# A change to a kernel

A Trainium2 kernel in raw Bass. Each change is traced through the code before it is run; then its result is given, and at the end why.

## The inputs

From the reference program:

~~~python
kernel_name = 'mk_gnn_preln_d1_gnn_r32_4bff94'
_drawn_inputs = setup_inputs
def setup_inputs(seed: int=0):
    np.random.seed(seed)
    _w = jnp.asarray
    def _rec_inputs():
        import jax
        import jax.numpy as jnp
        _gk = jax.random.key(seed)
        x = -1.686e-05 + 1 * jax.random.normal(jax.random.fold_in(_gk, 1), (3125, 160), jnp.float32)
        _s = jax.random.randint(jax.random.fold_in(_gk, 2), (25000,), 0, 3125, jnp.int32)
        _d = jax.random.randint(jax.random.fold_in(_gk, 3), (25000,), 0, 3125, jnp.int32)
        _loop = jnp.arange(3125, dtype=jnp.int32)
        src = jnp.concatenate([_s, _d, _loop])
        dst = jnp.concatenate([_d, _s, _loop])
        _o = jnp.argsort(dst, stable=True)
        src = src[_o]
        dst = dst[_o]
        edge_attr_4 = -0.000107899 + 1.00008 * jax.random.normal(jax.random.fold_in(_gk, 11), (53125, 4), jnp.float32)
        edge_attr_8 = jax.random.uniform(jax.random.fold_in(_gk, 12), (53125, 8), jnp.float32, 0.0, 1)
        return (x, src, dst, edge_attr_4, edge_attr_8)
    x, src, dst, edge_attr_4, edge_attr_8 = _rec_inputs()
    def _L0_gnn_setup():
        import jax, jax.numpy as jnp
        import numpy as np
        N = 50000
        E = 25000
        MUL0 = 64
        MUL1 = 32
        NB = 8
        HID = 64
        WNUM = MUL0 + MUL0 + MUL1 + MUL1
        D_IN = MUL0 + 3 * MUL1
        AVG_DEG = E / N
        key = jax.random.key(seed)
        ks = jax.random.split(key, 16)
        p = lambda i, s: jax.random.normal(ks[i], s, jnp.float32)
        return {'node_features': p(0, (N, D_IN)), 'edge_sh': p(1, (E, 4)), 'edge_embed': jax.random.uniform(ks[2], (E, NB), jnp.float32), 'W1_s': p(3, (MUL0, MUL0)), 'W1_v': p(4, (MUL1, MUL1)), 'fc_w1': p(5, (NB, HID)), 'fc_b1': jnp.zeros((HID,), jnp.float32), 'fc_w2': p(6, (HID, WNUM)) * 0.1, 'fc_b2': jnp.zeros((WNUM,), jnp.float32), 'W2_s': p(7, (96, 96)), 'W2_v': p(8, (96, MUL1)), 'Wsc_s': p(9, (MUL0, 96)), 'Wsc_v': p(10, (MUL1, MUL1)), 'edge_index': jax.random.randint(ks[11], (2, E), 0, N)}
    _L0_gnn_all = _L0_gnn_setup()
    _L0_gnn_in = {k: v for k, v in _L0_gnn_all.items() if k in ('W1_s', 'W1_v', 'fc_w1', 'fc_b1', 'fc_w2', 'fc_b2', 'W2_s', 'W2_v', 'Wsc_s', 'Wsc_v')}
    del _L0_gnn_all
    return {'x': x, 'src': src, 'dst': dst, 'edge_attr_4': edge_attr_4, 'edge_attr_8': edge_attr_8, 'L0_gnn_W1_s': _L0_gnn_in['W1_s'], 'L0_gnn_W1_v': _L0_gnn_in['W1_v'], 'L0_gnn_fc_w1': _L0_gnn_in['fc_w1'], 'L0_gnn_fc_b1': _L0_gnn_in['fc_b1'], 'L0_gnn_fc_w2': _L0_gnn_in['fc_w2'], 'L0_gnn_fc_b2': _L0_gnn_in['fc_b2'], 'L0_gnn_W2_s': _L0_gnn_in['W2_s'], 'L0_gnn_W2_v': _L0_gnn_in['W2_v'], 'L0_gnn_Wsc_s': _L0_gnn_in['Wsc_s'], 'L0_gnn_Wsc_v': _L0_gnn_in['Wsc_v']}
def setup_inputs(seed=0):
    import zlib
    import numpy as np
    out = dict(_drawn_inputs(seed))
    spreads = {'L0_gnn_fc_b1': (0.0, 0.1), 'L0_gnn_fc_b2': (0.0, 0.1)}
    factors = {}
    for name, (base, spread) in spreads.items():
        noise = np.random.default_rng([zlib.crc32(name.encode()), seed]).standard_normal(out[name].shape)
        drawn = base * np.exp(spread * noise) if base else spread * noise
        out[name] = jnp.asarray(drawn.astype(out[name].dtype))
    for name, factor in factors.items():
        out[name] = (out[name] * factor).astype(out[name].dtype)
    return out
~~~

## The kernel

This version passes the check below. Parts that the changes do not touch are left out, as marked.

~~~python
from contextlib import ExitStack
import concourse.bass as bass
from concourse import mybir
F32 = mybir.dt.float32
I32 = mybir.dt.int32
ALU = mybir.AluOpType
ACT = mybir.ActivationFunctionType
AX = mybir.AxisListType
N = 3125
E = 53125
D = 160
S0, V0, NC = 64, 32, 3
VD = V0 * NC
NB, HID, WN = 8, 64, 192
TE = 128
QT = 4
NQ = -(-E // (TE * QT))
NT = NQ * QT
EP = NT * TE
SLOTS = 4
NI = NQ // SLOTS
WIN = 12
AC = 4
NTN = 125
NN = N // NTN
WIDE = 112
G = 5
NG = NN // G
LEAD = 3
EPS = 1e-5
DVE_CLEAR = 8192
WARM_NODES = 17
PC = 320
RAW_FROM, RAW_TO = 1, NI - 1
NR = RAW_TO - RAW_FROM
RG = 6
HEAD_RAW = 2
assert NR % RG == 0
NS, ROWS = 6, 32
SLOW_FROM = NI - NS
NA, ACT_ROWS = 3, 18
ACT_FROM = NI - NA
LAST = E - (NT - 1) * TE
FETCHED = [((SLOW_FROM + m) * SLOTS + 1) * QT + QT - 1 for m in range(NS)] + [
# ... lines 45 to 47 left out
def build(nc, x, src_raw, src_t, src_q, dst_t, dst_q, sh_t, emb_t, w1s, w1v, fc1, fb1, fc2, fb2, w2s, w2v, wscs, wscv, out):
    ctx = ExitStack()
    with ctx:
        def sb(name, shape, dt=F32):
            return ctx.enter_context(nc.sbuf_tensor(name, shape, dt))
        def sem(name):
            return ctx.enter_context(nc.semaphore(name))
# ... lines 55 to 64 left out
        fc1_sb = sb("fc1_sb", [128, 2 * HID])
        emb = sb("emb", [128, SLOTS, 2 * TE])
# ... lines 67 to 69 left out
        hid = sb("hid", [128, 2, 2, TE])
# ... lines 71 to 75 left out
        M = sb("M", [128, QT, WIN])
        S = sb("S", [128, 2, QT, WIN, 4])
# ... lines 78 to 81 left out
        ps = ctx.enter_context(nc.psum_tensor("ps", [128, 8, 512], F32))
# ... lines 83 to 94 left out
        table = nc.dram_tensor("table", [N, D], F32, kind="Internal").ap()
# ... lines 96 to 98 left out
        def vec(ap):
            return ap.rearrange("p (m c) -> p c m", c=NC)
        tmp = ctx.enter_context(ExitStack())
        def sbt(name, shape, dt=F32):
            return tmp.enter_context(nc.sbuf_tensor(name, shape, dt))
# ... lines 104 to 146 left out
        TABLE_IN = 32 * len(stores)
        def hT_ps(t):
            return ps[0:VD, t % 4, 0:2 * NTN].rearrange("p (a n) -> p a n", a=2)
        def prod_ps(t):
            return ps[0:NTN, 4 + (t // 2) % 3, 256 * (t % 2):256 * (t % 2) + S0 + 128]
        minb_ps, most_ps = ps[:, 7, 0:NT], ps[0:1, 3, 0:NQ]
        def pair_ps(k):
            return ps[0:NTN, 4 + k % 3, :].rearrange("p (t d) -> p t d", d=256)[:, :, 0:D]
        def node_sp(sp):
            sp.dma_start(raw_i[:, :], src_raw).then_inc(s_rawi, 16)
            for g in range(NG):
                for lo, hi in ((0, WIDE), (WIDE, NTN)):
                    sp.dma_start(x_sb[lo:hi, g * G:g * G + G, :], xv[lo:hi, g * G:g * G + G, :]).then_inc(s_x[g], 16)
            sp.dma_start(src_sb[:, :], src_t).then_inc(s_src, 16)
            sp.dma_start(dq[:, :, :], dst_q).then_inc(s_dq, 16)
            sp.dma_start(dst_sb[:, :], dst_t).then_inc(s_idx, 16)
            for m, t in enumerate(FETCHED):
                sp.dma_start(slow_i[:, m * TE:m * TE + TE], src_q[t:t + 1, :]).then_inc(s_slow, 16)
            sp.dma_start(sh_sb[:, :, :], sh_t).then_inc(s_idx, 16)
            sp.wait_ge(s_oz, 1)
            for dst, w in other_loads:
                sp.dma_start(dst, w).then_inc(s_wo, 16)
            for t0, t1, pairs in stores:
                sp.wait_ge(s_sb, pairs)
                for lo, hi in ((0, WIDE), (WIDE, NTN)):
                    sp.dma_start(tablev[lo:hi, t0:t1, :], prod[lo:hi, t0:t1, :]).then_inc(s_tabw, 16)
            sp.wait_ge(s_spread, 1)
        def node_pool(pool):
            nc.gpsimd.memset(ident[:, :], 0.0).then_inc(s_ident, 1)
            pool.wait_ge(s_ident, 1)
            nc.gpsimd.affine_select(out=ident[:, :], in_=ident[:, :], compare_op=ALU.not_equal, fill=1.0, base=0,
                                    pattern=[[-1, 128]], channel_multiplier=1).then_inc(s_ident, 1)
            nc.gpsimd.iota(qrow[:, :], pattern=[[0, 1]], base=0, channel_multiplier=NTN,
                           allow_small_or_imprecise_dtypes=True).then_inc(s_iota, 1)
            nc.gpsimd.memset(fc1_sb[:, :], 0.0)
            nc.gpsimd.memset(fc2_sb[:, :, :], 0.0)
# ... lines 183 to 185 left out
            nc.gpsimd.iota(iota[:, :], pattern=[[1, WIN]], base=0, channel_multiplier=0,
                           allow_small_or_imprecise_dtypes=True).then_inc(s_iota, 1)
            pool.wait_ge(s_rawi, 16)
            for r in range(NR):
                nc.gpsimd.indirect_dma_start(
                    raw[:, r, :], None, x,
                    bass.IndirectOffsetOnAxis(ap=raw_i[:, r:r + 1], axis=0)).then_inc(s_raw[r // RG], 16)
            pool.wait_ge(s_src, 16)
            pool.wait_ge(s_spread, 1)
        def node_act(act):
            for dst, w in node_loads:
# ... lines 197 to 207 left out
            def h_columns(t):
                act.wait_ge(s_hT, t + 1)
                nc.scalar.activation(hT[:, t, :, :], hT_ps(t), ACT.Relu).then_inc(s_hTsb, 1)
            def products(k):
                t1 = min(2 * k + 2, NN)
                act.wait_ge(s_prod, t1)
                nc.scalar.copy(prod[:, 2 * k:t1, :], pair_ps(k)[:, 0:t1 - 2 * k, :]).then_inc(s_sb, 1)
            def clear(lo, hi):
                nc.scalar.copy(agg[:, lo:hi], zero[:, 0:1].broadcast_to([128, hi - lo])).then_inc(s_cact, 1)
            def std(g):
                act.wait_ge(s_stat, g + 1)
                sl = slice(g * G, g * G + G)
                nc.scalar.activation(rstd[:, sl], meanvar[:, sl, 1], ACT.Sqrt, bias=eps[0:NTN, 0:1]).then_inc(s_std, 1)
            def raw_std(g):
                act.wait_ge(s_rmv, g + 1)
                sl = slice(g * RG, g * RG + RG)
                nc.scalar.activation(raw_rstd[:, sl], raw_mv[:, sl, 1], ACT.Sqrt, bias=eps[:, 0:1]).then_inc(s_rstd2, 1)
# ... lines 225 to 238 left out
        def node_dve(dve):
            chain = [0]
            def link(ins):
                chain[0] += 1
                ins.then_inc(s_dve, 1)
                dve.wait_ge(s_dve, chain[0])
            def tile_stats(g):
                dve.wait_ge(s_x[g], 32)
                for t in range(g * G, g * G + G):
                    nc.vector.bn_stats(stats[:, t, :], x_sb[:, t, :]).then_inc(s_tstat, 1)
            def mean_and_variance(g):
                dve.wait_ge(s_tstat, g * G + G)
                for t in range(g * G, g * G + G):
                    ins = nc.vector.bn_aggr(meanvar[:, t, :], stats[:, t, :])
                ins.then_inc(s_stat, 1)
            def scale_and_bias(g):
                sl = slice(g * G, g * G + G)
                dve.wait_ge(s_std, g + 1)
                link(nc.vector.reciprocal(rstd[:, sl], rstd[:, sl]))
                nc.vector.scalar_tensor_tensor(nmr[:, sl], meanvar[:, sl, 0], -1.0, rstd[:, sl],
                                               ALU.mult, ALU.mult).then_inc(s_rstd, 1)
                dve.wait_ge(s_rstd, g + 1)
            def normalised(g):
                for t in range(g * G, g * G + G):
                    nc.vector.tensor_scalar(z_sb[:, t, :], x_sb[:, t, :], rstd[:, t:t + 1], nmr[:, t:t + 1],
                                            ALU.mult, ALU.add).then_inc(s_z, 1)
# ... lines 265 to 278 left out
            def output_weights():
                dve.wait_ge(s_wo, 16 * len(other_loads))
                dve.wait_ge(s_wn, 16 * len(node_loads))
                nc.vector.tensor_tensor(w_own[:, :, :], w_v_in[:, 1, :].unsqueeze(1).broadcast_to([VD, NC, V0]),
                                        own_c[:, :].unsqueeze(2).broadcast_to([VD, NC, V0]), ALU.mult)
                for ap, k in ((wo_v[:, :], c), (wo_s[0:96, :], c), (wo_s[96:128, :], c * 3.0 ** -0.5)):
                    nc.vector.tensor_scalar_mul(ap, ap, k)
            def raw_moments(g):
                dve.wait_ge(s_raw[g], 16 * RG)
                for r in range(g * RG, g * RG + RG):
                    nc.vector.bn_stats(raw_stats[:, r, :], raw[:, r, :]).then_inc(s_rstat, 1)
                dve.wait_ge(s_rstat, g * RG + RG)
                for r in range(g * RG, g * RG + RG):
                    ins = nc.vector.bn_aggr(raw_mv[:, r, :], raw_stats[:, r, :])
                ins.then_inc(s_rmv, 1)
            def raw_scale(g):
                sl = slice(g * RG, g * RG + RG)
                dve.wait_ge(s_rstd2, g + 1)
                nc.vector.reciprocal(raw_rstd[:, sl], raw_rstd[:, sl])
                nc.vector.tensor_copy(raw_mean[:, sl], raw_mv[:, sl, 0]).then_inc(s_rinv, 1)
            def windows():
                dve.wait_ge(s_idx, 32)
                dve.wait_ge(s_minb, 1)
                nc.vector.scalar_tensor_tensor(dstrel[:, 0:NT], dst_sb[:, :], float(WIN), minb_ps,
                                               ALU.add, ALU.subtract)
                nc.vector.tensor_scalar_add(base[:, :], minb_ps[0:1, :], -float(WIN)).then_inc(s_base, 1)
            def passes_needed():
                dve.wait_ge(s_row, 1)
                link(nc.vector.tensor_reduce(widest[:, :], most_ps, AX.X, ALU.max))
                nc.vector.tensor_scalar_add(widest_i[:, :], widest[:, :], 1.0).then_inc(s_spread, 1)
                dve.wait_ge(s_base, 1)
                dve.wait_ge(s_spread, 1)
            nc.vector.memset(zero[:, :], 0.0).then_inc(s_zero, 1)
            nc.vector.memset(eps[:, :], EPS).then_inc(s_zero, 1)
            nc.vector.memset(ps[64:96, 0:4, 0:2 * NTN], 0.0)
            nc.vector.memset(ps[64:96, 0, 2 * TE:3 * TE], 0.0).then_inc(s_pz, 1)
            nc.vector.memset(ones[:, :], 1.0).then_inc(s_ones, 1)
            nc.vector.memset(w_s[S0:VD, :], 0.0)
# ... lines 317 to 343 left out
        def node_pe(pe):
# ... lines 345 to 348 left out
            for t in range(NN + 2):
# ... lines 350 to 356 left out
                if t >= 2:
# ... lines 358 to 364 left out
                    nc.tensor.matmul(prod_ps(u)[:, S0:S0 + 128], hT[:, u, 1, :], w_tab[:, :],
                                     start=True, stop=True).then_inc(s_prod, 1)
            pe.wait_ge(s_ones, 1)
            pe.wait_ge(s_mm, 1)
            nc.tensor.matmul(minb_ps, ones[:, :], diag.rearrange("p q t -> p (q t)"),
                             start=True, stop=True).then_inc(s_minb, 1)
            nc.tensor.transpose(most_ps, most[:, :], ident[0:NQ, 0:NQ]).then_inc(s_row, 1)
            pe.wait_ge(s_hTsb, NN)
            pe.wait_ge(s_sb, (NN + 1) // 2)
# ... lines 374 to 377 left out
        P = sb("P", [128, 2, QT, PC])
        hr = sb("hr", [128, D])
        hrT = sb("hrT", [VD, 2, TE])
        aggT = sb("aggT", [128, AC, NTN])
        hTt = sb("hTt", [VD, 2, NTN])
# ... lines 383 to 388 left out
        p_slow = [sem(f"p_slow{m}") for m in range(len(FETCHED))]
        p_hidps, p_hid, p_w, p_prod, p_S, p_out, p_agg, p_win = (
            sem("p_" + n) for n in ("hidps", "hid", "w", "prod", "S", "out", "agg", "win"))
        p_rstat, p_rmv, p_rstd, p_rinv, p_rsub, p_rh = (
            sem("p_" + n) for n in ("rstat", "rmv", "rstd", "rinv", "rsub", "rh"))
        p_prime, p_seed, p_M = (sem("p_" + n) for n in ("prime", "seed", "M"))
        n_cols, n_ps, n_act, n_xh, n_xlast, n_gate, n_res, n_out = (
            sem("n_" + n) for n in ("cols", "ps", "act", "xh", "xlast", "gate", "res", "out"))
        pass_sems = p_emb + p_gath + p_last + p_slow + [p_rstat, p_rmv, p_rstd, p_rinv, p_rsub, p_rh, p_prime, p_seed, p_M, p_hidps, p_hid, p_w, p_prod, p_S, p_out, p_agg, p_win,
                                      n_cols, n_ps, n_act, n_xh, n_xlast, n_gate, n_res, n_out]
        hid_ps = ps[:, 0, 0:2 * TE]
        rawT_ps = ps[0:VD, 0, 2 * TE:4 * TE].rearrange("p (a n) -> p a n", a=2)
        raw_ps = ps[:, 0, 2 * TE:2 * TE + D]
        def landed(i, u):
            whole = (i + 1) * (16 * QT)
            if u == 1 and isinstance(i, int) and i >= SLOW_FROM:
                return whole - 16 * (i - SLOW_FROM + 1)
            if u == 2 and isinstance(i, int) and i >= ACT_FROM:
                return whole - 16 * (i - ACT_FROM + 1)
            if u < SLOTS - 1 or isinstance(i, int) and i < RAW_FROM:
                return whole
            return i * (16 * QT - 16) + 16 * (QT + RAW_FROM - 1)
        def w_ps(u):
            return ps[:, 2 + 2 * (u % 2):4 + 2 * (u % 2), :].rearrange("p b (j w) -> p (b j) w", j=2)
        def out_ps(q):
            bank = 0 if isinstance(q, int) and q == NQ - 2 else 6
            return ps[:, bank, 0:QT * WIN * AC].rearrange("p (j n c) -> p j n c", j=QT, c=AC)
        def last_ps(j):
            lo = WIN * AC * (j % 2) * (j < 2)
            return ps[:, (2, 2, 3, 6)[j], lo:lo + WIN * AC].rearrange("p (n c) -> p n c", c=AC)
        o_ps = [ps[0:NTN, 7, 0:WN], ps[0:NTN, 7, 0:WN], ps[0:NTN, 1, 0:WN]]
        def of(t):
            return 0 if not isinstance(t, int) or t < NN - 2 else t - (NN - 3)
        node_sp(nc.sync)
        node_pool(nc.gpsimd)
        node_act(nc.scalar)
        node_dve(nc.vector)
        node_pe(nc.tensor)
        end = nc.values_load(widest_i[0:1, 0:1], min_val=1, max_val=N + WIN,
                             skip_runtime_bounds_check_because="dst lies in [0, N)")
        def passes():
            with nc.Block() as block:
                @block.sync
                def _(sp):
                    def embeddings(i, u):
                        q = i * SLOTS + u
                        if i > 0:
                            sp.wait_ge(p_hidps, q - SLOTS + 2)
                        sp.dma_start(emb[0:2 * NB, u:u + 2, :], emb_t[:, q * 2 * TE:(q + 2) * 2 * TE].rearrange(
                            "p (u e) -> p u e", u=2)).then_inc(p_emb[u // 2], 16)
                    def store(t):
                        sp.wait_ge(n_res, t + 1)
                        sp.dma_start(out[bass.ds(t * NTN, NTN), :], res[of(t)][:, :]).then_inc(n_out, 16)
                    def fetch(m, p, r):
                        sp.dma_start(slow[p:p + 1, m, :], table[bass.ds(r, 1), :]).then_inc(p_slow[m], 16)
                    def indices(n0, n1):
                        return nc.values_load_multi_w_load_instructions(
                            slow_i[0:1, n0:n1], engines=[mybir.EngineType.SP], min_val=0, max_val=N - 1,
                            skip_runtime_bounds_check_because="src lies in [0, N)")[1]
                    for i in range(NI):
                        n0 = ROWS * (i - 1)
                        n1 = min(n0 + ROWS, NS * TE)
                        for u in range(SLOTS):
# ... lines 452 to 456 left out
                            if 0 <= n0 < n1:
                                if u == 0:
                                    idx = indices(n0, n1)
                                for n in range(n0 + ROWS * u // SLOTS, min(n0 + ROWS * (u + 1) // SLOTS, n1)):
                                    fetch(n // TE, n % TE, idx[n - n0])
                            if i == NI - 2 and u == 0:
                                m = NS + NA
                                for p, r in enumerate(indices(m * TE, m * TE + LAST)):
                                    fetch(m, p, r)
                            if i > LEAD and u == SLOTS - 1:
                                store(i - LEAD - 1)
                    store(NN - 3)
                    store(NN - 2)
                    sp.wait_ge(n_res, NN)
                    sp.dma_start(out[N - NTN:N - NTN + WIDE, :], res[2][0:WIDE, :]).then_inc(n_out, 16)
                    sp.wait_ge(n_out, 16 * NN + 16)
                @block.gpsimd
                def _(pool):
                    pool.wait_ge(s_tabw, TABLE_IN)
                    for q in range(NQ):
                        u = q % SLOTS
                        if q >= SLOTS:
                            pool.wait_ge(p_prod, q - SLOTS + 1)
                            pool.wait_ge(p_w, q - 1)
                        raw_tile = u == SLOTS - 1 and q // SLOTS >= RAW_FROM
                        slow_tile = u == 1 and q // SLOTS >= SLOW_FROM or u == 2 and q // SLOTS >= ACT_FROM
                        for j in range(QT - raw_tile - slow_tile):
                            t = q * QT + j
                            arrived = p_gath[u] if q < NQ - 1 else p_last[j]
                            nc.gpsimd.indirect_dma_start(
                                gath[:, u, j, :], None, table,
                                bass.IndirectOffsetOnAxis(ap=src_sb[:, t:t + 1], axis=0)).then_inc(arrived, 16)
                    for u in range(SLOTS):
                        pool.wait_ge(p_gath[u], landed(NI - 1 - u // (SLOTS - 1), u))
                    for j in range(QT - 1):
                        pool.wait_ge(p_last[j], 16)
                @block.scalar
                def _(act):
                    def node_columns(t, added):
                        act.wait_ge(p_agg, added)
                        if not (isinstance(t, int) and t == 0):
                            act.wait_ge(n_ps, t)
                        nc.scalar.copy(aggT[:, :, :], agg[:, bass.ds(t * (NTN * AC), NTN * AC)].rearrange(
                            "p (n c) -> p c n", c=AC))
                        nc.scalar.copy(hTt.rearrange("p a n -> p (a n)"),
                                       hT_flat[:, bass.ds(t * (2 * NTN), 2 * NTN)]).then_inc(n_cols, 1)
                    def node_tile(t):
                        k = of(t)
                        act.wait_ge(n_ps, t + 1)
                        if not (isinstance(t, int) and (t == 0 or k)):
                            act.wait_ge(n_out, t * 16)
                        nc.scalar.activation(gates[k][:, :], o_ps[k][:, S0:96], ACT.Silu)
                        nc.scalar.activation(res[k][:, 0:S0], o_ps[k][:, 0:S0], ACT.Silu).then_inc(n_act, 1)
                    def step(i, u, tile=None):
                        q = i * SLOTS + u
                        act.wait_ge(p_hidps, q + 1)
                        if not (isinstance(i, int) and q < 2):
                            act.wait_ge(p_w, q - 1)
                        ins = nc.scalar.activation(hid[:, u % 2, :, :].rearrange("p g e -> p (g e)"), hid_ps, ACT.Silu,
                                                   bias=fb1_sb[:, 0:1])
                        if i >= SLOW_FROM and u == 0:
                            act.wait_ge(p_slow[i - SLOW_FROM], 16 * TE)
                            act.wait_ge(p_prod, q - 2)
                            ins = nc.scalar.copy(gath[:, 1, QT - 1, :], slow[:, i - SLOW_FROM, :])
                        if i >= ACT_FROM and u == 1:
                            act.wait_ge(p_slow[NS + i - ACT_FROM], 16 * TE)
                            act.wait_ge(p_prod, q - 2)
                            ins = nc.scalar.copy(gath[:, 2, QT - 1, :], slow[:, NS + i - ACT_FROM, :])
                        if i >= RAW_TO and u == 2:
                            act.wait_ge(p_slow[NS + NA], 16 * LAST)
                            act.wait_ge(p_prod, q - 2)
                            ins = nc.scalar.copy(gath[:, SLOTS - 1, QT - 1, :], slow[:, NS + NA, :])
                        with_raw = RAW_FROM <= i < RAW_TO
                        if with_raw and u == 1:
                            ins = nc.scalar.copy(hrT[:, :, :], rawT_ps)
                        if with_raw and u == 2:
                            act.wait_ge(p_prod, q - 2)
                            ins = nc.scalar.copy(gath[:, SLOTS - 1, QT - 1, :], raw_ps)
                        ins.then_inc(p_hid, 1)
                        if isinstance(i, int) and i == 0 and u < 2:
                            act.wait_ge(p_prime, 2 * u + 2)
                        else:
                            act.wait_ge(p_prod, q - 1)
                        nc.scalar.copy(w_ps(u)[:, :, 0:WN],
                                       fb2_sb[:, :].unsqueeze(1).broadcast_to([128, QT, WN])).then_inc(p_seed, 1)
                        if tile is not None and u == 0:
                            node_columns(tile, q * QT - 2 * QT)
                        if tile is not None and u == 1:
                            node_tile(tile)
                        if 1 <= i:
                            fetch_rows(i, u)
# ... lines 548 to 563 left out
                    def raw_std(g):
                        act.wait_ge(p_rmv, g - HEAD_RAW + 1)
                        sl = slice(g * RG, g * RG + RG)
                        nc.scalar.activation(raw_rstd[:, sl], raw_mv[:, sl, 1], ACT.Sqrt,
                                             bias=eps[:, 0:1]).then_inc(p_rstd, 1)
# ... lines 569 to 583 left out
                def _(dve):
# ... lines 585 to 587 left out
                    dve.wait_ge(p_win, 1)
                    nc.vector.tensor_scalar_mul(base_i[:, :], base[:, :], float(AC)).then_inc(p_win, 1)
                    dve.wait_ge(p_win, 2)
                    def matches(q):
                        t = q * QT
                        if not (isinstance(q, int) and q == 0):
                            dve.wait_ge(p_S, q)
                        nc.vector.tensor_tensor(M[:, :, :], iota[:, :].unsqueeze(1).broadcast_to([128, QT, WIN]),
                                                dstrel[:, bass.ds(t, QT)].unsqueeze(2).broadcast_to([128, QT, WIN]),
                                                ALU.is_equal).then_inc(p_M, 1)
                    def selectors(q, u):
                        dve.wait_ge(p_M, q + 1)
                        nc.vector.tensor_tensor(
                            S[:, u % 2, :, :, :], M[:, :, :].unsqueeze(3).broadcast_to([128, QT, WIN, 4]),
                            sh_sb[:, bass.ds(q * QT, QT), :].unsqueeze(2).broadcast_to([128, QT, WIN, 4]),
                            ALU.mult).then_inc(p_S, 1)
                    def products(i, q, u):
                        dve.wait_ge(p_gath[u], landed(i, u))
                        dve.wait_ge(p_w, q + 1)
                        w, g, pu = w_ps(u), gath[:, u, :, :], P[:, u % 2, :, :]
                        nc.vector.tensor_tensor(pu[:, :, 0:128].rearrange("p j (a m) -> p j a m", a=2),
                                                w[:, :, 0:128].rearrange("p j (a m) -> p j a m", a=2),
                                                g[:, :, 0:S0].unsqueeze(2).broadcast_to([128, QT, 2, S0]), ALU.mult)
                        for a in range(2):
                            lo = 128 + V0 * a
                            ins = nc.vector.tensor_tensor(
                                pu[:, :, 128:PC].rearrange("p j (c a m) -> p j c a m", c=NC, a=2)[:, :, :, a, :],
                                w[:, :, lo:lo + V0].unsqueeze(2).broadcast_to([128, QT, NC, V0]),
                                g[:, :, S0:D].rearrange("p j (c m) -> p j c m", c=NC), ALU.mult)
                        ins.then_inc(p_prod, 1)
                    def last_products(j):
                        u = SLOTS - 1
                        if j < QT - 1:
                            dve.wait_ge(p_last[j], 16)
                        dve.wait_ge(p_w, NQ)
                        w, g, pj = w_ps(u)[:, j, :], gath[:, u, j, :], P[:, u % 2, j, :]
                        nc.vector.tensor_tensor(
# ... lines 625 to 627 left out
                        nc.vector.tensor_tensor(
                            pj[:, 128:PC].rearrange("p (c a m) -> p c a m", c=NC, a=2),
                            w[:, 128:WN].rearrange("p (a m) -> p a m", a=2).unsqueeze(1).broadcast_to([128, NC, 2, V0]),
                            g[:, S0:D].rearrange("p (c m) -> p c m", c=NC).unsqueeze(2).broadcast_to([128, NC, 2, V0]),
                            ALU.mult).then_inc(p_prod, 1)
                    def columns(q):
                        return nc.values_load_multi_w_load_instructions(
                            base_i[0:1, bass.ds(q * QT, QT)], engines=[mybir.EngineType.DVE], min_val=0,
                            max_val=(N - 1) * AC, skip_runtime_bounds_check_because="base is clamped to [0, N)")[1]
                    def add_windows(q, u, cols, more=True):
                        dve.wait_ge(p_out, q + 1)
                        for j in range(QT):
                            if more and j == 0:
                                matches(q + 2)
                            if more and j == 1:
                                selectors(q + 2, u)
                            if not (isinstance(q, int) and q == 0 and j == 0):
                                dve.wait_ge(p_agg, q * QT + j)
                            a = agg[:, bass.ds(cols[j], WIN * AC)]
                            nc.vector.tensor_tensor(a, out_ps(q)[:, j, :, :].rearrange("p n c -> p (n c)"), a,
                                                    ALU.add).then_inc(p_agg, 1)
                    def last_add(j, col):
                        dve.wait_ge(p_out, NQ + max(j, 1))
                        dve.wait_ge(p_agg, NT - QT + j)
                        a = agg[:, bass.ds(col, WIN * AC)]
                        nc.vector.tensor_tensor(a, last_ps(j).rearrange("p n c -> p (n c)"), a, ALU.add).then_inc(p_agg, 1)
                    def with_input(t):
                        if not (isinstance(t, int) and (t == 0 or of(t))):
                            dve.wait_ge(n_res, t)
                        nc.vector.scalar_tensor_tensor(xh[of(t)][:, :], z_flat[:, bass.ds(t * D, D)], 0.0,
                                                       x_flat[:, bass.ds(t * D, D)], ALU.max, ALU.add).then_inc(
                                                           n_xlast if of(t) else n_xh, 1)
                    def gated(t):
                        dve.wait_ge(n_act, t + 1)
                        g = gates[of(t)][:, :].unsqueeze(1).broadcast_to([NTN, NC, V0])
                        v = o_ps[of(t)][:, 96:192].rearrange("p (c m) -> p c m", c=NC)
                        nc.vector.tensor_tensor(vec(res[of(t)][:, S0:D]), v, g, ALU.mult).then_inc(n_gate, 1)
                    def residual(t):
                        if of(t):
                            dve.wait_ge(n_xlast, of(t))
                        else:
                            dve.wait_ge(n_xh, t + 1)
                        dve.wait_ge(n_gate, t + 1)
                        r = res[of(t)][:, :]
                        nc.vector.tensor_tensor(r, r, xh[of(t)][:, :], ALU.add).then_inc(n_res, 1)
                    def raw_moments(g):
                        dve.wait_ge(s_raw[g], 16 * RG)
                        for r in range(g * RG, g * RG + RG):
                            nc.vector.bn_stats(raw_stats[:, r, :], raw[:, r, :]).then_inc(p_rstat, 1)
                        dve.wait_ge(p_rstat, (g - HEAD_RAW + 1) * RG)
                        for r in range(g * RG, g * RG + RG):
                            ins = nc.vector.bn_aggr(raw_mv[:, r, :], raw_stats[:, r, :])
                        ins.then_inc(p_rmv, 1)
                    def raw_scale(g):
                        sl = slice(g * RG, g * RG + RG)
                        dve.wait_ge(p_rstd, g - HEAD_RAW + 1)
                        nc.vector.reciprocal(raw_rstd[:, sl], raw_rstd[:, sl])
                        nc.vector.tensor_copy(raw_mean[:, sl], raw_mv[:, sl, 0]).then_inc(p_rinv, 1)
                        dve.wait_ge(p_rinv, g - HEAD_RAW + 1)
                    def raw_rows(i):
                        r = i - RAW_FROM
                        nc.vector.tensor_tensor(hr[:, :], raw_flat[:, bass.ds(r * D, D)],
                                                raw_mean[:, bass.ds(r, 1)].broadcast_to([128, D]),
                                                ALU.subtract).then_inc(p_rsub, 1)
                        dve.wait_ge(p_rsub, r + 1)
                        nc.vector.scalar_tensor_tensor(hr[:, :], hr[:, :], 0.0,
                                                       raw_rstd[:, bass.ds(r, 1)].broadcast_to([128, D]),
                                                       ALU.max, ALU.mult).then_inc(p_rh, 1)
                    def step(i, u, tile=None):
                        q = i * SLOTS + u
                        if isinstance(i, int) and q < 2:
                            matches(q)
                            selectors(q, u)
                        else:
                            cols = columns(q - 2)
                            if tile is not None and u == 0:
                                dve.wait_ge(n_cols, tile + 1)
                            if isinstance(i, int) and q == NQ - 1:
                                return last(tile, u, cols)
                            add_windows(q - 2, u, cols)
                        products(i, q, u)
                        if tile is not None:
                            if u == 1:
                                with_input(tile)
                            if u == 2:
                                gated(tile)
                        if u == 2 and not (isinstance(i, int) and (i < RAW_FROM - 1 or i + 1 >= RAW_TO)):
                            if not (isinstance(i, int) and i < RAW_FROM):
                                dve.wait_ge(p_hidps, q)
                            raw_rows(i + 1)
                        if tile is not None:
                            if u == 3:
                                residual(tile)
                            if u == 3 and isinstance(i, int) and i == NI - 2:
                                with_input(NN - 2)
                                with_input(NN - 1)
                    def last(tile, u, third):
                        cols, rest = columns(NQ - 2), columns(NQ - 1)
                        add_windows(NQ - 3, u, third)
                        last_products(0)
                        residual(tile)
                        last_products(1)
                        dve.wait_ge(n_cols, NN - 1)
                        add_windows(NQ - 2, SLOTS - 2, cols, more=False)
                        last_products(2)
                        last_products(3)
                        for j in range(QT):
                            last_add(j, rest[j])
                        gated(NN - 2)
                        residual(NN - 2)
                        gated(NN - 1)
                        residual(NN - 1)
                    for i in range(LEAD + 1):
                        for u in range(SLOTS):
# ... lines 742 to 744 left out
                            if i == 1 and u < NR // RG - HEAD_RAW:
                                raw_scale(HEAD_RAW + u)
                    with dve.Fori(LEAD + 1, SLOW_FROM) as i:
                        for u in range(SLOTS):
                            step(i, u, i - LEAD)
                    for i in range(SLOW_FROM, NI):
                        for u in range(SLOTS):
                            step(i, u, i - LEAD)
                    dve.wait_ge(p_agg, NT)
                @block.tensor
                def _(pe):
                    def prime(bank):
                        nc.tensor.matmul(ps[:, bank, 0:256 + WN], x_flat[:, 0:128], x_flat[:, 0:256 + WN],
                                         start=True, stop=True).then_inc(p_prime, 1)
                    def hidden(i, q, u):
                        with_raw = not (isinstance(i, int) and (i < RAW_FROM or i >= RAW_TO))
                        if with_raw and u == 1:
                            pe.wait_ge(p_rh, i - RAW_FROM + 1)
                        pe.wait_ge(p_emb[u // 2], (i + 1) * 16)
                        if not (isinstance(q, int) and q < 1):
                            pe.wait_ge(p_hid, q)
                        ins = nc.tensor.matmul(hid_ps, fc1_sb[:, :], emb[:, u, :], start=True, stop=True)
                        if with_raw and u == 1:
                            nc.tensor.transpose(rawT_ps[0:S0, 0, :], hr[:, 0:S0], ident[:, :])
                            ins = nc.tensor.transpose(rawT_ps[:, 1, :], hr[:, S0:D], ident[:, :])
                        if with_raw and u == 2:
                            nc.tensor.matmul(raw_ps[:, 0:S0], hrT[0:S0, 0, :], w_s[0:S0, 0:S0], start=True, stop=True)
                            ins = nc.tensor.matmul(raw_ps[:, S0:D], hrT[:, 1, :], w_tab[:, 0:VD], start=True, stop=True)
                        ins.then_inc(p_hidps, 1)
                    def weights(q, u):
                        pe.wait_ge(p_hid, q + 1)
                        pe.wait_ge(p_seed, q + 1)
                        for g in range(2):
                            ins = nc.tensor.matmul(w_ps(u)[:, 2 * g:2 * g + 2, 0:WN], hid[:, u % 2, g, :], fc2_sb[:, :, :],
                                                   start=False, stop=True, skip_group_check=True)
                        ins.then_inc(p_w, 1)
                    def scatter_tile(pj, sj, oj):
                        nc.tensor.matmul(oj[0:64, :, 0:3], pj[:, 64:128], sj[:, :, 1:4], start=True, stop=True)
                        nc.tensor.matmul(oj[0:64, :, 3], pj[:, 0:64], sj[:, :, 0], start=True, stop=True)
                        for c in range(NC):
                            lo = 128 + 64 * c
                            ins = nc.tensor.matmul(oj[64:128, :, c:4:3 - c], pj[:, lo:lo + 64], sj[:, :, 0:2 + c:1 + c],
                                                   start=(c == 0), stop=(c == NC - 1), skip_group_check=True)
                        return ins
                    def scatter(q, u):
                        pe.wait_ge(p_prod, q + 1)
                        pe.wait_ge(p_S, q + 1)
                        if isinstance(q, int) and q == NQ - 2:
                            pe.wait_ge(p_hid, NQ)
                        elif not (isinstance(q, int) and q < 1):
                            pe.wait_ge(p_agg, q * QT)
                        for j in range(QT):
                            ins = scatter_tile(P[:, u % 2, j, :], S[:, u % 2, j, :, :], out_ps(q)[:, j, :, :])
                        ins.then_inc(p_out, 1)
                    def last_scatter(j):
                        u = SLOTS - 1
                        pe.wait_ge(p_prod, NQ + j)
                        if j == 0:
                            pe.wait_ge(p_S, NQ)
                        if j == 3:
                            pe.wait_ge(p_agg, NT - 2 * QT)
                        scatter_tile(P[:, u % 2, j, :], S[:, u % 2, j, :, :], last_ps(j)).then_inc(p_out, 1)
                    def own_part(o, h0, h1):
                        nc.tensor.matmul(o[:, 0:96], h0, w_s[:, S0:], start=True, stop=False, skip_group_check=True)
                        nc.tensor.matmul(o[:, 96:192], h1, w_own.rearrange("p c k -> p (c k)"),
                                         start=False, stop=False, skip_group_check=True)
                    def sums_part(o, sums):
                        nc.tensor.matmul(o[:, 0:96], sums[3], wo_s[:, :], start=False, stop=False, skip_group_check=True)
                        for k in range(NC):
                            ins = nc.tensor.matmul(o[:, 96 + V0 * k:96 + V0 * (k + 1)], sums[k][0:VD, :], wo_v[:, :],
                                                   start=False, stop=(k == NC - 1), skip_group_check=True)
                        ins.then_inc(n_ps, 1)
                    def node_tile(t):
                        pe.wait_ge(n_cols, t + 1)
                        if not (isinstance(t, int) and t == 0):
                            pe.wait_ge(n_gate, t)
                        own_part(o_ps[0], hTt[:, 0, :], hTt[:, 1, :])
                        sums_part(o_ps[0], [aggT[:, k, :] for k in range(AC)])
                    def step(i, u, tile=None):
                        q = i * SLOTS + u
                        first = isinstance(i, int) and i == 0
                        hidden(i, q, u)
                        if not (first and u < 1):
                            weights(q - 1, u - 1)
                        if not (first and u < 2):
                            scatter(q - 2, u)
                        if tile is not None and u == 1:
                            node_tile(tile)
                    for i in range(LEAD + 1):
                        for u in range(SLOTS):
                            if i == 0 and u < 2:
                                prime(2 + 2 * u)
                                prime(3 + 2 * u)
                            step(i, u, i - LEAD if i >= LEAD else None)
                    with pe.Fori(LEAD + 1, RAW_TO) as i:
                        for u in range(SLOTS):
                            step(i, u, i - LEAD)
                    for u in range(SLOTS):
                        step(RAW_TO, u, RAW_TO - LEAD)
                    weights(NQ - 1, SLOTS - 1)
                    scatter(NQ - 2, 0)
                    own_part(o_ps[2], hT[:, NN - 1, 0, :], hT[:, NN - 1, 1, :])
                    last_scatter(0)
                    last_scatter(1)
                    node_tile(NN - 2)
                    last_scatter(2)
                    last_scatter(3)
                    pe.wait_ge(p_agg, NT)
                    sums_part(o_ps[2], [agg_v[:, N - NTN:N, k] for k in range(AC)])
            nums = [s.num for s in pass_sems]
            assert max(nums) - min(nums) + 1 == len(nums)
# ... lines 856 to 860 left out
def kernel(**inputs):
# ... lines 862 to 869 left out
    emb = np.pad(a["edge_attr_8"], ((0, pad), (0, 0))).reshape(NQ, 2, 2, TE, NB).transpose(2, 4, 0, 1, 3)
    emb = emb.reshape(2 * NB, NQ * 2 * TE)
# ... lines 872 to 889 left out
    aps = [nc.dram_tensor(k, v.shape, mybir.dt.from_np(v.dtype), kind="ExternalInput").ap() for k, v in arrays.items()]
    o = nc.dram_tensor("out", (N, D), F32, kind="ExternalOutput").ap()
# ... lines 892 to 895 left out
~~~

## The check

Each version is built for the chip and then run in the instruction-level simulator with its race detector on. The run must end, and the outputs must be finite and agree with the reference within bounds. A version can fail by a data race, a semaphore race, a deadlock, NaN or inf, wrong values, a read of memory that it has not written, or a refusal by the build. The simulator fills memory that was never written with NaN and refuses most reads of bytes that still belong to an earlier tile.

## Change 1, to the kernel above

~~~diff
--- before.py
+++ after.py
@@ -396,7 +396,8 @@
             sem("n_" + n) for n in ("cols", "ps", "act", "xh", "xlast", "gate", "res", "out"))
         pass_sems = p_emb + p_gath + p_last + p_slow + [p_rstat, p_rmv, p_rstd, p_rinv, p_rsub, p_rh, p_prime, p_seed, p_M, p_hidps, p_hid, p_w, p_prod, p_S, p_out, p_agg, p_win,
                                       n_cols, n_ps, n_act, n_xh, n_xlast, n_gate, n_res, n_out]
-        hid_ps = ps[:, 0, 0:2 * TE]
+        def hid_ps(u):
+            return ps[:, u % 2, 0:2 * TE]
         rawT_ps = ps[0:VD, 0, 2 * TE:4 * TE].rearrange("p (a n) -> p a n", a=2)
         raw_ps = ps[:, 0, 2 * TE:2 * TE + D]
         def landed(i, u):
@@ -410,13 +411,12 @@
             return i * (16 * QT - 16) + 16 * (QT + RAW_FROM - 1)
         def w_ps(u):
             return ps[:, 2 + 2 * (u % 2):4 + 2 * (u % 2), :].rearrange("p b (j w) -> p (b j) w", j=2)
-        def out_ps(q):
-            bank = 0 if isinstance(q, int) and q == NQ - 2 else 6
-            return ps[:, bank, 0:QT * WIN * AC].rearrange("p (j n c) -> p j n c", j=QT, c=AC)
+        def out_ps(u):
+            return ps[:, 6 + u % 2, 0:QT * WIN * AC].rearrange("p (j n c) -> p j n c", j=QT, c=AC)
         def last_ps(j):
             lo = WIN * AC * (j % 2) * (j < 2)
-            return ps[:, (2, 2, 3, 6)[j], lo:lo + WIN * AC].rearrange("p (n c) -> p n c", c=AC)
-        o_ps = [ps[0:NTN, 7, 0:WN], ps[0:NTN, 7, 0:WN], ps[0:NTN, 1, 0:WN]]
+            return ps[:, (2, 2, 3, 7)[j], lo:lo + WIN * AC].rearrange("p (n c) -> p n c", c=AC)
+        o_ps = [ps[0:NTN, 1, 2 * TE:2 * TE + WN], ps[0:NTN, 1, 2 * TE:2 * TE + WN], ps[0:NTN, 0, 0:WN]]
         def of(t):
             return 0 if not isinstance(t, int) or t < NN - 2 else t - (NN - 3)
         node_sp(nc.sync)
@@ -475,9 +475,9 @@
                     pool.wait_ge(s_tabw, TABLE_IN)
                     for q in range(NQ):
                         u = q % SLOTS
-                        if q >= SLOTS:
-                            pool.wait_ge(p_prod, q - SLOTS + 1)
-                            pool.wait_ge(p_w, q - 1)
+                        if q >= SLOTS and q % 2 == 0:
+                            pool.wait_ge(p_prod, q - SLOTS + 2)
+                            pool.wait_ge(p_w, q)
                         raw_tile = u == SLOTS - 1 and q // SLOTS >= RAW_FROM
                         slow_tile = u == 1 and q // SLOTS >= SLOW_FROM or u == 2 and q // SLOTS >= ACT_FROM
                         for j in range(QT - raw_tile - slow_tile):
@@ -512,7 +512,7 @@
                         act.wait_ge(p_hidps, q + 1)
                         if not (isinstance(i, int) and q < 2):
                             act.wait_ge(p_w, q - 1)
-                        ins = nc.scalar.activation(hid[:, u % 2, :, :].rearrange("p g e -> p (g e)"), hid_ps, ACT.Silu,
+                        ins = nc.scalar.activation(hid[:, u % 2, :, :].rearrange("p g e -> p (g e)"), hid_ps(u), ACT.Silu,
                                                    bias=fb1_sb[:, 0:1])
                         if i >= SLOW_FROM and u == 0:
                             act.wait_ge(p_slow[i - SLOW_FROM], 16 * TE)
@@ -527,7 +527,7 @@
                             act.wait_ge(p_prod, q - 2)
                             ins = nc.scalar.copy(gath[:, SLOTS - 1, QT - 1, :], slow[:, NS + NA, :])
                         with_raw = RAW_FROM <= i < RAW_TO
-                        if with_raw and u == 1:
+                        if with_raw and u == 0:
                             ins = nc.scalar.copy(hrT[:, :, :], rawT_ps)
                         if with_raw and u == 2:
                             act.wait_ge(p_prod, q - 2)
@@ -644,7 +644,7 @@
                             if not (isinstance(q, int) and q == 0 and j == 0):
                                 dve.wait_ge(p_agg, q * QT + j)
                             a = agg[:, bass.ds(cols[j], WIN * AC)]
-                            nc.vector.tensor_tensor(a, out_ps(q)[:, j, :, :].rearrange("p n c -> p (n c)"), a,
+                            nc.vector.tensor_tensor(a, out_ps(u)[:, j, :, :].rearrange("p n c -> p (n c)"), a,
                                                     ALU.add).then_inc(p_agg, 1)
                     def last_add(j, col):
                         dve.wait_ge(p_out, NQ + max(j, 1))
@@ -711,9 +711,9 @@
                                 with_input(tile)
                             if u == 2:
                                 gated(tile)
-                        if u == 2 and not (isinstance(i, int) and (i < RAW_FROM - 1 or i + 1 >= RAW_TO)):
+                        if u == 0 and not (isinstance(i, int) and (i < RAW_FROM - 1 or i + 1 >= RAW_TO)):
                             if not (isinstance(i, int) and i < RAW_FROM):
-                                dve.wait_ge(p_hidps, q)
+                                dve.wait_ge(p_hidps, q + 1)
                             raw_rows(i + 1)
                         if tile is not None:
                             if u == 3:
@@ -758,13 +758,13 @@
                                          start=True, stop=True).then_inc(p_prime, 1)
                     def hidden(i, q, u):
                         with_raw = not (isinstance(i, int) and (i < RAW_FROM or i >= RAW_TO))
-                        if with_raw and u == 1:
+                        if with_raw and u == 0:
                             pe.wait_ge(p_rh, i - RAW_FROM + 1)
                         pe.wait_ge(p_emb[u // 2], (i + 1) * 16)
-                        if not (isinstance(q, int) and q < 1):
-                            pe.wait_ge(p_hid, q)
-                        ins = nc.tensor.matmul(hid_ps, fc1_sb[:, :], emb[:, u, :], start=True, stop=True)
-                        if with_raw and u == 1:
+                        if not (isinstance(q, int) and q < 2):
+                            pe.wait_ge(p_hid, q - 1)
+                        ins = nc.tensor.matmul(hid_ps(u), fc1_sb[:, :], emb[:, u, :], start=True, stop=True)
+                        if with_raw and u == 0:
                             nc.tensor.transpose(rawT_ps[0:S0, 0, :], hr[:, 0:S0], ident[:, :])
                             ins = nc.tensor.transpose(rawT_ps[:, 1, :], hr[:, S0:D], ident[:, :])
                         if with_raw and u == 2:
@@ -789,12 +789,10 @@
                     def scatter(q, u):
                         pe.wait_ge(p_prod, q + 1)
                         pe.wait_ge(p_S, q + 1)
-                        if isinstance(q, int) and q == NQ - 2:
-                            pe.wait_ge(p_hid, NQ)
-                        elif not (isinstance(q, int) and q < 1):
-                            pe.wait_ge(p_agg, q * QT)
+                        if not (isinstance(q, int) and q < 2):
+                            pe.wait_ge(p_agg, (q - 1) * QT)
                         for j in range(QT):
-                            ins = scatter_tile(P[:, u % 2, j, :], S[:, u % 2, j, :, :], out_ps(q)[:, j, :, :])
+                            ins = scatter_tile(P[:, u % 2, j, :], S[:, u % 2, j, :, :], out_ps(u)[:, j, :, :])
                         ins.then_inc(p_out, 1)
                     def last_scatter(j):
                         u = SLOTS - 1
@@ -823,24 +821,29 @@
                     def step(i, u, tile=None):
                         q = i * SLOTS + u
                         first = isinstance(i, int) and i == 0
-                        hidden(i, q, u)
+                        if u < SLOTS - 1:
+                            hidden(i, q + 1, u + 1)
+                        elif not (isinstance(i, int) and i == NI - 1):
+                            hidden(i + 1, q + 1, 0)
                         if not (first and u < 1):
                             weights(q - 1, u - 1)
                         if not (first and u < 2):
                             scatter(q - 2, u)
                         if tile is not None and u == 1:
                             node_tile(tile)
+                    hidden(0, 0, 0)
                     for i in range(LEAD + 1):
                         for u in range(SLOTS):
                             if i == 0 and u < 2:
                                 prime(2 + 2 * u)
                                 prime(3 + 2 * u)
                             step(i, u, i - LEAD if i >= LEAD else None)
-                    with pe.Fori(LEAD + 1, RAW_TO) as i:
+                    with pe.Fori(LEAD + 1, RAW_TO - 1) as i:
                         for u in range(SLOTS):
                             step(i, u, i - LEAD)
-                    for u in range(SLOTS):
-                        step(RAW_TO, u, RAW_TO - LEAD)
+                    for i in range(RAW_TO - 1, NI):
+                        for u in range(SLOTS):
+                            step(i, u, i - LEAD)
                     weights(NQ - 1, SLOTS - 1)
                     scatter(NQ - 2, 0)
                     own_part(o_ps[2], hT[:, NN - 1, 0, :], hT[:, NN - 1, 1, :])
~~~

### Trace

1. Hunks in order.
 - `hid_ps` becomes `hid_ps(u)`: banks 0 and 1, columns 0:256.
 - `out_ps(u)` alternates banks 6 and 7. `last_ps(3)` moves to bank 7. `o_ps[0]` and `o_ps[1]` move to bank 1, columns 256:448. `o_ps[2]` moves to bank 0.
 - Pool waits only at even q, on p_prod and p_w.
 - ACT reads `hid_ps(u)`; the `hrT` copy moves to u=0.
 - DVE adds from `out_ps(u)`; `raw_rows` moves to u=0 with p_hidps q+1.
 - PE `hidden` waits p_hid q-1 and does the raw transposes at u=0; `scatter` waits p_agg (q-1)*QT.
 - PE `step` issues `hidden` one q ahead, with a prologue `hidden(0, 0, 0)`, and its Fori is shortened.

2. Constants: 53125/512 gives NQ=104, NT=416, NI=26, NN=25, RAW_TO=25, SLOW_FROM=20, ACT_FROM=23.

3. Does `hidden` overwrite a bank still being read by the activation? PE step q issues hidden(q+1), which waits p_hid q. ACT step q-1, which read the same bank, raises p_hid to q on its last instruction. First trips: hidden(0) and hidden(1) need no wait; hidden(2) waits p_hid 1. Step 103 (i=25, u=3) issues no hidden, so 104 are issued in total. The activation of q waits p_hidps q+1. The pair closes.

4. Raw path. Is `hr` ready and free? DVE step 4i waits p_hidps 4i+1, which the transposes of row i raise, then runs raw_rows(i+1) and raises p_rh to i+1. hidden(i+1, ., 0) in PE step 4i+3 waits p_rh i+1. For i=0, raw_rows(1) has no earlier reader of `hr`. r=0 comes from the head groups; groups 2 and 3 (r=12..23) are scaled at i=1, before r=12 is needed at i=12. The final raw_rows(24) runs at i=23. ACT copies `hrT` in step 4i and raises p_hid to 4i+1; hidden(4i+2) waits exactly that. raw_ps lies in bank 0, as do hid_ps(0) and hid_ps(2). ACT finishes reading it with p_hid 4i+3, for which hidden(4i+4) waits. Closed by `pe.wait_ge(p_hid, q - 1)`.

5. Could the look-ahead hang? hidden(4i+4) in PE step 4i+3 needs DVE step 4i, whose products need p_w 4i+1 from PE step 4i+1, which is earlier on the queue. SP loads embeddings of q after p_hidps q-2, whose hidden calls were issued earlier. The Fori runs i=4..23, so hidden(i+1) stays below RAW_TO; the static loop handles 24 and 25, where hidden(25) rightly skips the raw part. No cycle appears in the printed lines.

6. Pool. At even q, gathers for q and q+1 follow. Slot reuse needs products(q-4) and products(q-3), that is p_prod q-2, and `q - SLOTS + 2` is q-2. p_w q needs weights(q-1), which needs seed q-1 and so p_prod q-2 only. For q=4: p_prod 2, p_w 4; neither needs gather 4. Closed.

7. Scatter. scatter(q) into bank 6+q%2 waits p_agg (q-1)*4, meaning windows up to q-2 are added. For q=2 that is 4. The u passed is that of step q+2, so parity agrees, and DVE also reads `out_ps(u)` with its step's u. scatter(102, 0) goes to bank 6. last_ps(3) in bank 7 waits p_agg 408, which covers q=101. last_ps(0) and last_ps(1) share bank 2, with last_add(0) held until p_out NQ+1, after both.

8. o_ps accumulation. own_part starts with start=True in bank 1. Does a `hidden` start=True clear its bits midway? In PE step 4i+1 the hidden call is for u=2 (bank 0) and comes before node_tile; own_part and sums_part are contiguous. The PSUM page of the Trainium skill says first_mm clears the whole bank's bits but no data, so the finished hid_ps(1) values survive. Arithmetic is sound. o_ps[2] in bank 0 is opened after `weights(NQ - 1, ...)` has waited p_hid 104, so no activation reads that bank any more.

9. Does bank 1 have two engines in it at once? It now holds hid_ps(1), hid_ps(3) and o_ps[0]. Take i=4, tile 1. In PE step 17 node_tile(1) writes bank 1 after `pe.wait_ge(n_cols, t + 1)` and `pe.wait_ge(n_gate, t)`. n_cols 2 is raised in ACT step 16. The other PE waits in step 17 are p_hid 17, p_seed 17, p_prod 16, p_S 16 and p_agg 56. ACT step 17 reads hid_ps(1) in bank 1 once p_hidps 18 and p_w 16 hold, and raises p_hid to 18 afterwards. No wait before node_tile asks for p_hid 18. The activation's read and these matmuls' writes are therefore unordered, in bank 1 and in the same quadrants.

10. The other direction. After node_tile(1), PE step 18 begins with hidden(19), u=3, writing bank 1 columns 0:256. Its waits are p_emb and p_hid 18. p_hid 18 comes from ACT step 17 before ACT calls node_tile(1), which reads o_ps[0] after `act.wait_ge(n_ps, t + 1)`. n_ps is raised by the matmul directly in front of hidden(19) on the PE queue. Both Silu reads of bank 1 and the PE write can thus start together. Nothing holds hidden(19) for n_act or n_gate; on PE, `n_gate` is only awaited by the next node_tile. DVE `gated(1)` in step 18 also reads bank 1 after n_act, unordered with hidden(19) and with ACT's read of hid_ps(3).

11. Do the bytes overlap? Columns 0:256 and 256:448 are disjoint, so there is no byte race and the values would be right. The bank is shared, though. The PSUM page of the Trainium skill says that two engines on one bank and quadrant collide even at disjoint columns, reads against reads included, and that the hardware does not arbitrate. In the version before the change bank 7 belonged to o_ps alone for the edge loop, and last_add's `max(j, 1)` waits out a neighbour in the same bank, so bank-level separation was being kept deliberately.

12. Weighing. Counts, parities, the raw path, Pool's pairing and the tail all close. The fault is the bank 1 sharing. It is first possible in step 13 (i=3, tile 0), where node_tile(0) waits for n_cols 1 but not for p_hid 14. Step 14's hidden(15) against ACT's Silu of o_ps[0] is likely on almost every schedule, since both follow the same matmul. The forecast is a PSUM bank conflict on bank 1; the remaining doubt is whether the detector judges by bank or by bytes.

Verdict before the run: it fails with a data race (chance of passing: 21 in 100).

### Result

The version failed with a data race.

~~~text
PsumBankConflict: PSUM bank conflict (core 0): PE WRITE(ps) and the earlier Activation READ(ps) both use PSUM bank 1, partitions 0-31, and nothing orders them: the earlier instruction is Activation instruction #132 and engine PE is only synchronized with Activation instructions through #127.
Prior Instruction I-7970 : ACT Activation wait:S[p_w]>=12 out=[dt.float32@hid_set+256:[[512, 128], [1, 256]]] in=[dt.float32@ps_set+512:[[4096, 128], [1, 256]], dt.float32@fb1_sb_set:[[1, 128], [1, 1]], 1, 0] func=ActivationFunctionType.Silu  update:S[p_hid]++1
Current Instruction I-13688 :  PE Matmult wait:S[n_cols]>=1 out=[dt.float32@ps_set+768:[[4096, 125], [1, 96]]] in=[dt.float32@w_s_set+64:[[160, 96], [1, 96]], dt.float32@hTt_set:[[250, 96], [1, 125]]] start_tensor_calc=True stop_tensor_calc=False tile_size=(128, 128) tile_position=(0, 0) 
~~~

## Trying a fix

Step 9 found it. PE's write at `ps_set+768`, waiting `n_cols` 1, is `own_part` of tile 0 in bank 1. ACT's read at `ps_set+512`, waiting `p_w` 12, is step 13's activation. Waiting out `gated` before `hidden` would deadlock; bank 7 can be handed over.

~~~diff
--- before.py
+++ after.py
@@ -417,5 +417,5 @@
             lo = WIN * AC * (j % 2) * (j < 2)
             return ps[:, (2, 2, 3, 7)[j], lo:lo + WIN * AC].rearrange("p (n c) -> p n c", c=AC)
-        o_ps = [ps[0:NTN, 1, 2 * TE:2 * TE + WN], ps[0:NTN, 1, 2 * TE:2 * TE + WN], ps[0:NTN, 0, 0:WN]]
+        o_ps = [ps[0:NTN, 7, 2 * TE:2 * TE + WN], ps[0:NTN, 1, 2 * TE:2 * TE + WN], ps[0:NTN, 0, 0:WN]]
         def of(t):
             return 0 if not isinstance(t, int) or t < NN - 2 else t - (NN - 3)
@@ -817,6 +817,6 @@
                         if not (isinstance(t, int) and t == 0):
                             pe.wait_ge(n_gate, t)
-                        own_part(o_ps[0], hTt[:, 0, :], hTt[:, 1, :])
-                        sums_part(o_ps[0], [aggT[:, k, :] for k in range(AC)])
+                        own_part(o_ps[of(t)], hTt[:, 0, :], hTt[:, 1, :])
+                        sums_part(o_ps[of(t)], [aggT[:, k, :] for k in range(AC)])
                     def step(i, u, tile=None):
                         q = i * SLOTS + u
@@ -828,7 +828,10 @@
                         if not (first and u < 1):
                             weights(q - 1, u - 1)
+                        if tile is not None and u == SLOTS - 1:
+                            pe.wait_ge(n_gate, tile + 1)
                         if not (first and u < 2):
                             scatter(q - 2, u)
                         if tile is not None and u == 1:
+                            pe.wait_ge(p_agg, (q - 1) * QT)
                             node_tile(tile)
                     hidden(0, 0, 0)
~~~

Before `node_tile`, `p_agg` 16i ends the DVE reads of scatter 4i-1; before scatter 4i+1, `n_gate` ends both readers of `o_ps[0]`. `gated` needs only weights 4i+2, issued earlier, so no cycle appears. Tile 23 takes bank 1 after `p_hid` 104, leaving bank 7 to `last_ps(3)`. The remaining risks are a group check where `scatter_tile` follows `own_part` in bank 7, and a second conflict hidden in the tail. Passing is likely. Chance of passing: 80 in 100.

The patched version passed the check.

The run confirms the cure in the simulator; the patched version was not run on a chip. The new waits order the two tenants of bank 7. Given up are `o_ps[0]` in bank 1, and PE's freedom to run `node_tile` before the adds from bank 7 finish or to run the next odd `scatter` before `gated`. The older `pe.wait_ge(n_gate, t)` in `node_tile` is now redundant. No run tested the `o_ps[of(t)]` lines alone. Besides weights 4i+2, `gated` needs scatter 4i, through the adds in front of it on DVE's queue, and ACT's `n_act`; PE issues scatter 4i and the matmul that raises `n_ps` ahead of the new wait too, so there is still no cycle. ACT's calls for tile 23 are in left-out lines, so that part of the argument rests on the passing run.

## Why change 1 failed

Two engines may not be in one PSUM bank and quadrant at once, even at disjoint columns; the Trainium skill's PSUM page says so, and the message reports it for columns 256:352 and 0:256 of bank 1. Before the change `o_ps[0]` had bank 7 to itself in the loop and `hid_ps` stayed in bank 0. A chip is exposed too: overlapping accesses raise PSUM_COLLISION, and a colliding reader mostly gets wrong data.

The trace in hindsight. The forecast was right. Step 9 decided it, and step 12 placed it at the reported pair. A clause of step 3 is false: it has ACT raise p_hid "on its last instruction", but in ACT's `step` the seed copy into `w_ps(u)`, and at some u `node_columns` or `node_tile`, follow `ins.then_inc(p_hid, 1)`. Its conclusion about `hid_ps` holds, since the activation comes before the increment, and step 10 has ACT's order right. Step 9's list of the other PE waits in step 17 leaves out `p_emb[1]`, for which `hidden(18)` waits; that wait does not ask for p_hid 18 either. Step 10 is false where it calls `gated(1)` unordered with `hidden(19)`: `gated(1)` follows products 18 on DVE's queue, these wait for p_w 19, and PE raises that with weights 18, behind `hidden(19)` on its own queue. Against ACT's read of `hid_ps(3)`, `gated(1)` is unordered, as step 10 has it. The result settles the doubt in step 12: for two engines in one PSUM bank and quadrant, the detector judges by bank, not by bytes. The second fault, in step 10 (`hidden(19)` against ACT's reads of `o_ps[0]`, and DVE's read of it against ACT's read of `hid_ps(3)`), was not reported by the run, which named the earlier pair. The patched version does not have it, since `o_ps[0]` leaves bank 1 and `o_ps[1]` enters it after the last `hidden`.

To carry over. When a change double-buffers a PSUM region into a second bank, list every other tenant of that bank and look for a wait, direct or carried through an engine's queue, that orders each pair of accesses by different engines to the same quadrant, even at disjoint columns. Check whether the consumer wait taken over for one tenant also covers the other.
